# A change to a kernel

A Trainium2 kernel in raw Bass. Each change is traced through the code before it is run; then its result is given, and at the end why.

## The inputs

From the reference program:

~~~python
kernel_name = 'mk_conv_attn_hybrid_d2_conv_nchw128_r2_aab419'
~~~

The reference program's inputs, by name, type and shape:

~~~text
x: float32 [4, 64, 32, 32]
L0_conv_W_in_f: float32 [64, 256]
L0_conv_conv_w_f: float32 [128, 2]
L0_conv_conv_b_f: float32 [128]
L0_conv_W_x_f: float32 [128, 40]
L0_conv_W_dt_f: float32 [8, 128]
L0_conv_b_dt_f: float32 [128]
L0_conv_A_log_f: float32 [128, 16]
L0_conv_D_f: float32 [128]
L0_conv_W_out_f: float32 [128, 64]
L0_conv_W_in_b: float32 [64, 256]
L0_conv_conv_w_b: float32 [128, 2]
L0_conv_conv_b_b: float32 [128]
L0_conv_W_x_b: float32 [128, 40]
L0_conv_W_dt_b: float32 [8, 128]
L0_conv_b_dt_b: float32 [128]
L0_conv_A_log_b: float32 [128, 16]
L0_conv_D_b: float32 [128]
L0_conv_W_out_b: float32 [128, 64]
L0_conv_gn_gamma: float32 [64]
L0_conv_gn_beta: float32 [64]
L1_attn_Wq: float32 [64, 64]
L1_attn_Wk: float32 [64, 64]
L1_attn_Wv: float32 [64, 64]
L1_ffn_sigma: float32 [16]
L1_ffn_phi: float32 [2048, 16]
L1_ffn_M_u: float32 [4, 3, 64, 64]
L1_ffn_M_phi_plus: float32 [4, 16, 64, 64]
L1_ffn_M_phi_minus: float32 [4, 16, 64, 64]
L1_ffn_log_weights: float32 [4]
L1_ffn_gumbel: float32 [4]
~~~

## The kernel

This version passes the check below. Parts that the changes do not touch are left out, as marked.

~~~python
from contextlib import ExitStack
import concourse.bass as bass
from concourse import mybir
F32 = mybir.dt.float32
BF16 = mybir.dt.bfloat16
F32R = mybir.dt.float32r
ALU = mybir.AluOpType
ACT = mybir.ActivationFunctionType
AX = mybir.AxisListType
B = 4
C = 64
L = 1024
H = 512
D = 128
N = 16
R = 8
# ... lines 17 to 19 left out
DIRS = "fb"
DEEP = 4
PAIR = 2
Y_LAG = 3
TILES = L // 128
SPANS = TILES // 2
SPAN = 2 * 128
EXPERTS = 4
# ... lines 28 to 34 left out
A_LOG_MAX = 60.0
PARTS = 3
BC = 2 * N
# ... lines 38 to 43 stand in the diff
    engine.wait_ge(semaphore, count)
class Shared:
    pass
def attention_tensors(nc, ctx):
    def sb(name, shape, dt=F32):
        return ctx.enter_context(nc.sbuf_tensor(name, shape, dt))
    a = Shared()
    a.ident = sb("ident", [128, 128])
# ... lines 52 to 68 left out
def norm_tensors(nc, ctx):
    def sb(name, shape, dt=F32):
        return ctx.enter_context(nc.sbuf_tensor(name, shape, dt))
    g = Shared()
    g.cols = sb("gn_cols", [C, 2])
# ... lines 74 to 119 left out
def norm_silu(nc, act, g, b):
    act.wait_ge(g.ready, b + 1)
    nc.scalar.activation(g.mixed[:, :], g.mixed[:, :], ACT.Silu, scale=g.gn[:, 4:5],
                         bias=g.gn[:, 5:6]).then_inc(g.act_ready, 1)
TOKEN_NORM = 5
def center_tokens(nc, dve, semaphore, count, v, cen, sq, small, lo=0, hi=TILES):
# ... lines 126 to 135 left out
def mamba_stage(nc, ins, a, g, e, x1):
    with ExitStack() as ctx:
        def sb(name, shape, dt=F32):
            return ctx.enter_context(nc.sbuf_tensor(name, shape, dt))
        def sem(name):
            return ctx.enter_context(nc.semaphore(name))
# ... lines 142 to 149 left out
        a_log = [p[:, DT_ROW + R + C:DT_ROW + R + C + N] for p in packed_inner]
        cols = [p[:, DT_ROW + R + C + N:] for p in packed_inner]
        w_dt = [sb(f"w_dt_{d}", [128, D]) for d in DIRS]
        a_neg = [sb(f"a_neg_{d}", [D, N]) for d in DIRS]
        ident = a.ident
# ... lines 155 to 200 stand in the diff
            @block.sync
            def _(sp):
                src = ins["x"].rearrange("b c t -> c b t")
                def load_x(lo, hi, done):
                    sp.dma_start(x_pair[0:C, lo:hi, 0:L], src[:, lo:hi, :]).then_inc(done, 16)
                    sp.dma_start(x_pair[C:, lo:hi, 1:], src[:, lo:hi, :]).then_inc(done, 16)
                sp.dma_start(packed_in[0][:, :, :], ins["packed_in_f"]).then_inc(first_in[0], 16)
                load_x(0, 1, first_in[0])
                for i, d in enumerate(DIRS):
                    if i:
                        sp.dma_start(packed_in[i][:, :, :], ins[f"packed_in_{d}"]).then_inc(first_in[i], 16)
                    sp.dma_start(packed_inner[i][:, :], ins[f"packed_inner_{d}"]).then_inc(weights_in, 16)
                    sp.dma_start(w_dt[i][DT_ROW:DT_ROW + R, :], ins[f"W_dt_{d}"]).then_inc(weights_in, 16)
# ... lines 214 to 216 left out
                sp.dma_start(x1[:, (B - 1) * L:], ins["x"][B - 1]).then_inc(a.weights_in, 16)
                for w, name in ((a.wq, "Wq"), (a.wk, "Wk")):
                    for j in range(2):
                        sp.dma_start(w[:, j, :], ins[name]).then_inc(a.weights_in, 16)
                sp.dma_start(a.wv[:, :], ins["Wv"]).then_inc(a.weights_in, 16)
                for j, name in enumerate(("log_weights", "gumbel")):
                    sp.dma_start(e.logits[:, j, :], bass.AP(ins[name].tensor, 0, [[0, 128], [1, EXPERTS]])
                                 ).then_inc(e.logits_in, 16)
                sp.dma_start(e.sigma[:, :], bass.AP(ins["sigma"].tensor, 0, [[0, 128], [1, FILTERS]])
                             ).then_inc(e.logits_in, 16)
                def store_rows(u, i):
# ... lines 228 to 250 stand in the diff
                for i, part in enumerate(zeros):
                    nc.gpsimd.memset(part, 0.0).then_inc(consts, 1)
                    pool.wait_ge(consts, i + 1)
# ... lines 254 to 272 left out
                pool.wait_ge(e.logits_in, 16 * 3)
                nc.gpsimd.tensor_tensor(e.sigma4[:, :], e.sigma[:, :], e.quarter[:, :], ALU.pow).then_inc(e.softmax_ready, 1)
                def residual(b):
# ... lines 276 to 295 stand in the diff
                            if i == 1 and last and s == 5:
                                pool.wait_ge(ln_step, TOKEN_NORM)
                                nc.gpsimd.tensor_tensor(a.small[:, 2, :], a.small[:, 1, :], a.minus_half[:, :],
# ... lines 299 to 304 stand in the diff
                batch(B - 1, last=True)
            @block.tensor
            def _(pe):
                def project(i, b, w, done, ps=ps_w):
# ... lines 309 to 320 stand in the diff
                    for h, out in enumerate(halves(ps_w)):
                        mm = nc.tensor.matmul(out[0:DT_ROW + R, :], w_x[i], halves(xc[i])[h], start=True, stop=True)
                    mm.then_inc(xdb_ready, 1)
                def dt_in(u, i):
                    pe.wait_ge(dt_low_ready, u + 1)
                    for h, out in enumerate(halves(ps_w)):
# ... lines 327 to 343 stand in the diff
                                                  start=(i == 0), stop=(i == 1))
                    mm.then_inc(out_ready, 1)
                def batch(b, first=False, last=False):
                    for i in range(2):
                        u = 2 * b + i
                        for s in range(N):
# ... lines 350 to 374 stand in the diff
                        delta, parity = divmod(t, 2)
                        mm = nc.tensor.transpose(ps_w[:, t * C:(t + 1) * C],
                                                 x1[:, SPAN * delta + parity:SPAN * (delta + 1):2], ident[0:C, 0:C])
                    mm.then_inc(tok_psum, 1)
# ... lines 379 to 384 stand in the diff
                def queries_or_keys(w, done):
                    for h, out in enumerate(halves(ps_w)):
                        mm = nc.tensor.matmul(out, w[:, :, :].rearrange("d j e -> d (j e)"), xn_t[:, h * H:(h + 1) * H],
                                              start=True, stop=True)
                    mm.then_inc(done, 1)
# ... lines 390 to 402 left out
                first_attention = {2: tokens, 8: normed, 11: queries, 14: keys}
# ... lines 404 to 406 left out
                project(0, 0, w_conv[0][:, :], xp_ready)
                project(0, 0, w_gate[0], z_ready, ps=ps_y)
# ... lines 409 to 414 stand in the diff
                    batch(b)
                batch(B - 1, last=True)
                for k in range(2 * N - Y_LAG, 2 * N):
# ... lines 418 to 424 stand in the diff
                    act.wait_ge(z_ready, u + 1)
                    at_least(act, gate_ready, u)
# ... lines 427 to 433 stand in the diff
                    at_least(act, gated_ready, u - 1)
                    nc.scalar.activation(gate[i][:, :], z_raw[:, :], ACT.Silu).then_inc(gate_ready, 1)
                    if norm is not None:
                        norm_silu(nc, act, g, norm)
                    nc.scalar.preload_act_table_set("natural_log_exp_and_others")
                def norm_take(b):
                    act.wait_ge(out_ready, b + 1)
                    at_least(act, g.x1_ready, b)
                    nc.scalar.activation(mixed[:, :], ps_w[0:C, :], ACT.Copy).then_inc(g.mixed_ready, 1)
                def take_low(u, i):
                    act.wait_ge(xdb_ready, u + 1)
                    at_least(act, dt_psum_ready, u)
                    at_least(act, bc_out, 16 * u)
                    nc.scalar.activation(dt_low[BC_ROW:DT_ROW + R, :], ps_w[BC_ROW:DT_ROW + R, :],
# ... lines 448 to 454 stand in the diff
                    act.wait_ge(exp_ready, u + 2)
                    nc.scalar.activation(one_plus[:, :], soft[:, :], ACT.Identity, bias=1.0).then_inc(one_plus_ready, 1)
                    act.wait_ge(one_plus_ready, u + 1)
# ... lines 458 to 482 stand in the diff
                                    act.wait_ge(xnt_psum, 1)
                                    nc.scalar.activation(xn_t, ps_w[0:C, :], ACT.Copy).then_inc(xnt_ready, 1)
                                if s == 12:
                                    act.wait_ge(q_psum, 1)
                                    nc.scalar.activation(a.q_parts[:, :], ps_w[:, :], ACT.Copy,
                                                         scale=float(C) ** -0.5).then_inc(q_high_ready, 1)
                                if s == 15:
                                    act.wait_ge(k_psum, 1)
                                    nc.scalar.activation(a.k_high[:, :], ps_w[:, :], ACT.Copy).then_inc(k_high_ready, 1)
                                continue
                            if first and i == 0 and s == 1:
# ... lines 494 to 510 stand in the diff
                nc.scalar.activation(gate[0][:, :], ps_y[:, :], ACT.Silu).then_inc(gate_ready, 1)
                nc.scalar.preload_act_table_set("natural_log_exp_and_others")
                take_low(0, 0)
                act.wait_ge(a_log_ready, 2)
                for i in range(2):
                    last = nc.scalar.activation(a_neg[i][:, :], a_log[i], ACT.Exp)
# ... lines 517 to 526 stand in the diff
                batch(B - 1, last=True)
# ... lines 528 to 568 stand in the diff
                    center_tokens(nc, dve, ln_step, 0, a.tok, cen, sq, a.small)
                def norm_x():
                    dve.wait_ge(ln_rstd, 1)
                    nc.vector.tensor_tensor(xn, cen, a.small[:, 2, :].unsqueeze(2).to_broadcast([128, TILES, C]),
                                            ALU.mult).then_inc(xn_ready, 1)
                def split_q():
                    dve.wait_ge(q_high_ready, 1)
                    nc.vector.scalar_tensor_tensor(out=a.q_parts[C:, :], in0=ps_w[C:, :], scalar=float(C) ** -0.5,
                                                   in1=a.q_parts[C:, :].bitcast(F32), op0=ALU.mult,
                                                   op1=ALU.subtract).then_inc(q_ready, 1)
                    nc.vector.tensor_copy(a.q_row[0:C, :], a.q_parts[0:C, :].bitcast(F32)).then_inc(q_ready, 1)
                def split_k():
                    dve.wait_ge(k_high_ready, 1)
                    nc.vector.tensor_tensor(a.k_one[0:C, :], ps_w[0:C, :], a.k_high[0:C, :].bitcast(F32),
                                            ALU.subtract).then_inc(k_ready, 1)
                def take_values():
                    dve.wait_ge(v_psum, 1)
                    nc.vector.tensor_copy(a.v_one[:, :, 0:C], ps_w[:, 0:H].rearrange("p (i c) -> p i c", i=TILES)
                                          ).then_inc(v_ready, 1)
                first_attention = {4: center_x, 6: norm_x, 13: split_q}
# ... lines 589 to 622 stand in the diff
                dve.wait_ge(weights_in, WEIGHTS)
                for i in range(2):
                    nc.vector.tensor_scalar(a_log[i], a_log[i], A_LOG_MAX, None, ALU.min).then_inc(a_log_ready, 1)
                dve.wait_ge(first_in[1], FIRST[1])
                nc.vector.tensor_tensor(w_conv[1][:, :], w_in[1], taps[1], ALU.mult).then_inc(w_conv_ready, 1)
# ... lines 628 to 635 stand in the diff
                batch(B - 1, last=True)
# ... lines 637 to 643 stand in the diff
        def sb(name, shape, dt=F32):
            return ctx.enter_context(nc.sbuf_tensor(name, shape, dt))
        def sem(name):
            return ctx.enter_context(nc.semaphore(name))
        ident, tok, small = a.ident, a.tok, a.small
# ... lines 649 to 686 left out
        PIECES, BLOCKS_T = len(pieces), len(blocks)
        EARLY = TILES - 2
        def halves(t):
            return [t[:, h * H:(h + 1) * H] for h in range(L // H)]
# ... lines 691 to 695 left out
        with nc.Block() as block:
# ... lines 697 to 727 left out
            def _(pe):
# ... lines 729 to 820 left out
                def batch(b, first=False, last=False):
# ... lines 822 to 868 left out
            def _(act):
# ... lines 870 to 891 left out
                def row(b, d):
# ... lines 893 to 912 left out
                def batch(b, first=False, last=False):
                    if not last:
                        take_x(b + 1)
                    row(b, 0)
                    if not first:
                        keep_x2(b - 1)
                    at_least(act, tok_ready, b)
                    nc.scalar.activation(tok_res[:, :, :], tok[:, :, :], ACT.Copy).then_inc(tok_res_ready, 1)
                    if not last:
                        take_tokens(b + 1)
                    exp(b, 0, 0)
                    row(b, 1)
                    take_output(b, 0)
                    exp(b, 1, 0)
                    row(b, 2)
                    exp(b, 1, 1)
                    take_output(b, 1)
                    exp(b, 2, 0)
                    row(b, 3)
                    exp(b, 2, 1)
                    exp(b, 2, 2)
                    take_output(b, 2)
                    exp(b, 3, 0)
                    if not last:
                        take_normed(b + 1, 0)
                    exp(b, 3, 1)
                    if not first:
                        keep_u(b - 1)
                    exp(b, 3, 2)
                    if not last:
                        take_normed(b + 1, 1)
                    exp(b, 3, 3)
                    if not last:
                        take_qk(b + 1)
                    take_output(b, 3)
# ... lines 948 to 958 left out
            def _(dve):
                wide = [128, TILES, C]
# ... lines 961 to 1000 left out
                def maximum(b, d):
                    at_least(dve, row_psum, SPANS * (b - 1) + d + 1)
                    tiles = slice(2 * d, 2 * d + 2)
                    for c, (i, at, n) in enumerate(pieces):
# ... lines 1005 to 1009 left out
                        count = PIECES * b + c + 1
# ... lines 1011 to 1022 left out
                def output(b, d):
# ... lines 1024 to 1030 left out
                    for j in range(2):
                        last = nc.vector.scalar_tensor_tensor(out=tok2[:, 2 * d + j, :], in0=got[:, j, 0:C],
# ... lines 1033 to 1035 left out
                def batch(b, first=False, last=False):
                    maximum(b, 0)
                    if not first:
                        center_x2(b - 1)
                    maximum(b, 1)
                    maximum(b, 2)
                    maximum(b, 3)
                    output(b, 0)
                    if first:
                        norm_stats(nc, dve, g, B - 1)
                    if not last:
                        center_x(b + 1)
                    if first:
                        norm_scale(nc, dve, g, B - 1)
                    else:
                        norm_x2(b - 1)
                    if not last:
                        norm_x(b + 1)
                    output(b, 1)
                    output(b, 2)
                    if last:
                        center_x2(b, 3, 0, EARLY)
                    else:
                        split_qk(b + 1)
                    output(b, 3)
                    if not last:
                        take_values(b + 1)
# ... lines 1063 to 1070 left out
def weight_tensors(nc, ctx):
    def sb(name, shape, dt=F32):
        return ctx.enter_context(nc.sbuf_tensor(name, shape, dt))
# ... lines 1074 to 1087 left out
def expert_tensors(nc, ctx, e):
    def sb(name, shape, dt=F32):
        return ctx.enter_context(nc.sbuf_tensor(name, shape, dt))
# ... lines 1091 to 1115 left out
    for slot in range(2):
# ... lines 1117 to 1132 left out
def expert_weights(nc, dve, e):
# ... lines 1134 to 1145 left out
    at = 8 + EXPERTS - 1
# ... lines 1147 to 1156 left out
def weigh_and_sum(nc, pool, e):
    pool.wait_ge(e.wk_ready, EXPERTS)
    pool.wait_ge(e.weights_in, EXPERT_LOADS)
    done = 0
# ... lines 1161 to 1179 left out
def tap_blocks(nc, pool, e):
    done = 0
# ... lines 1182 to 1212 left out
def expert_stage(nc, ins, att, e, x2, u_all, u_high, u_low, out):
    HEAD_BANDS = [(0, 64, 3), (64, 128, 2)]
    HEAD = 128
# ... lines 1216 to 1219 left out
    with ExitStack() as ctx:
        def sb(name, shape, dt=F32):
            return ctx.enter_context(nc.sbuf_tensor(name, shape, dt))
        def sem(name):
            return ctx.enter_context(nc.semaphore(name))
# ... lines 1225 to 1248 left out
        with nc.Block() as block:
# ... lines 1250 to 1275 left out
            def _(pe):
# ... lines 1277 to 1283 left out
                def convolve(slot, q, source, at):
                    shift = source
                    hankel = e.hankel[slot]
                    row = H + 2
# ... lines 1288 to 1467 left out
~~~

## The check

Each version is built for the chip and then run in the instruction-level simulator with its race detector on. The run must end, and the outputs must be finite and agree with the reference within bounds. A version can fail by a data race, a semaphore race, a deadlock, NaN or inf, wrong values, a read of memory that it has not written, or a refusal by the build. The simulator fills memory that was never written with NaN and refuses most reads of bytes that still belong to an earlier tile. The race detector takes semaphore waits and drains, with what follows from them, as order. Queue order serves between TensorE's matmuls and transposes, except in the row-tile case below; on another engine it does not order a compute instruction's write after an earlier compute instruction's read, whatever the distance. It also counts as data races, when nothing orders them, two engines on one PSUM bank and 32-partition quadrant, reads included; two matmuls from different row tiles of one tiling mode into one bank and quadrant; and two Pool instructions in which different Q7 cores both read or both write the same 16 partitions, the cores being counted from each operand's start partition. A wait on an engine's compute instruction covers its earlier compute instructions. Most reads of SBUF or PSUM bytes last written under another tensor's name are refused, padding included.

## Change 1, to the kernel above

~~~diff
--- before.py
+++ after.py
@@ -38,6 +38,9 @@
 DT_ROW = PARTS * BC
 BC_ROW = DT_ROW - BC
 BC_DEEP = 4
+POOL_STATES = (2, 5, 9, 15)
+SHARE = len(POOL_STATES)
+SHARE_AHEAD = 3
 def at_least(engine, semaphore, count):
     if isinstance(count, int) and count <= 0:
         return
@@ -155,46 +158,60 @@
         xc = [sb(f"xc_{d}", [D, L]) for d in DIRS]
         gate = [sb(f"gate_{d}", [D, L]) for d in DIRS]
         dt = [sb(f"dt_{d}", [D, L]) for d in DIRS]
-        dtx = [sb(f"dtx_{d}", [D, L]) for d in DIRS]
+        dtx = sb("dtx", [D, L])
         bc_rows = nc.dram_tensor("bc_rows", (2, 2 * N, L), F32, kind="Internal").ap()
         gated = [sb(f"gated_{d}", [D, L]) for d in DIRS]
         z_raw = sb("z_raw", [D, L])
-        scratch = sb("scratch", [D, L])
         soft = sb("soft", [D, L])
+        rectified = sb("rectified", [D, L])
+        minus_ident = sb("minus_ident", [128, 128])
+        skip = [sb(f"skip_{d}", [D, D]) for d in DIRS]
         one_plus = sb("one_plus", [D, L])
         dt_low = sb("dt_low", [128, L])
         decay = [sb(f"decay_{i}", [D, L]) for i in range(DEEP)]
         hidden = [sb(f"hidden_{i}", [D, L]) for i in range(DEEP)]
-        bc_wide = [sb(f"bc_wide_{i}", [D, 2, L]) for i in range(BC_DEEP)]
+        b_wide = [sb(f"b_wide_{i}", [D, L]) for i in range(BC_DEEP)]
+        c_wide = [sb(f"c_wide_{i}", [D, L]) for i in range(BC_DEEP)]
+        drive = sb("drive", [D, L])
         prod = [sb(f"prod_{i}", [D, L]) for i in range(PAIR)]
         mixed = g.mixed
         xn_t = z_raw[0:C, :]
         cen, sq = (soft[:, j * H:(j + 1) * H].rearrange("p (i c) -> p i c", c=C) for j in range(2))
         xn = one_plus[:, 0:H].rearrange("p (i c) -> p i c", c=C)
-        ps_d = [ctx.enter_context(nc.psum_tensor(f"ps_d{i}", [128, L], F32)) for i in range(PAIR)]
+        ps_x = ctx.enter_context(nc.psum_tensor("ps_x", [128, L], F32))
+        ps_d = ctx.enter_context(nc.psum_tensor("ps_d", [128, L], F32))
         ps_y = ctx.enter_context(nc.psum_tensor("ps_y", [128, L], F32))
         ps_w = ctx.enter_context(nc.psum_tensor("ps_w", [128, L], F32))
         names = """weights_in x_in z_taken consts w_conv_ready a_ready bc_out
             decay_ready drive_ready hidden_ready prod_ready prod_summed xp_ready xc_ready
             z_ready gate_ready xdb_ready dt_low_ready
-            dt_psum_ready abs_ready exp_ready ln_ready relu_ready dt_ready dtx_ready y_taken gated_ready
-            out_ready a_log_ready one_plus_ready lost_ready tok_psum tok_ready ln_step ln_rstd xn_ready
+            dt_psum_ready abs_ready exp_ready ln_ready relu_ready dt_ready dtx_ready dtx_kept gated_ready
+            out_ready a_log_ready one_plus_ready minus_one_ready dt_summed share_ready diag_ready tok_psum tok_ready ln_step ln_rstd xn_ready
             xnt_psum xnt_ready q_psum q_high_ready q_ready k_psum k_high_ready k_ready v_psum v_ready"""
         (weights_in, x_in, z_taken, consts, w_conv_ready, a_ready, bc_out,
          decay_ready, drive_ready, hidden_ready, prod_ready, prod_summed, xp_ready, xc_ready,
          z_ready, gate_ready, xdb_ready, dt_low_ready,
-         dt_psum_ready, abs_ready, exp_ready, ln_ready, relu_ready, dt_ready, dtx_ready, y_taken,
-         gated_ready, out_ready, a_log_ready, one_plus_ready, lost_ready, tok_psum, tok_ready, ln_step,
+         dt_psum_ready, abs_ready, exp_ready, ln_ready, relu_ready, dt_ready, dtx_ready, dtx_kept,
+         gated_ready, out_ready, a_log_ready, one_plus_ready, minus_one_ready, dt_summed, share_ready, diag_ready,
+         tok_psum, tok_ready, ln_step,
          ln_rstd, xn_ready, xnt_psum, xnt_ready, q_psum, q_high_ready, q_ready, k_psum, k_high_ready,
          k_ready, v_psum, v_ready,
          ) = [sem(name) for name in names.split()]
         first_in = [sem(f"first_in_{d}") for d in DIRS]
-        bc_in = [sem(f"bc_in_{i}") for i in range(BC_DEEP)]
+        b_in = [sem(f"b_in_{i}") for i in range(BC_DEEP)]
+        c_in = [sem(f"c_in_{i}") for i in range(BC_DEEP)]
         FIRST = 16 * 3, 16
         WEIGHTS = 16 * (2 * 3 + 1)
         X_LOADS = 16 * 2
         CONSTS = 8
-        AHEAD = [[0], [1, 2], [3, 4]] + [[s + 2] for s in range(3, N - 2)] + [[], []]
+        AHEAD = 2
+        LAST_SHARE = POOL_STATES[1:2]
+        def shared(last):
+            return LAST_SHARE if last else POOL_STATES
+        def driven_before(u, s, last=False):
+            return (N - SHARE) * u + s - sum(p < s for p in shared(last))
+        def shared_before(u, s, last=False):
+            return SHARE * u + sum(p < s for p in shared(last))
         def halves(t):
             return [t[:, h * H:(h + 1) * H] for h in range(L // H)]
         with nc.Block() as block:
@@ -228,23 +245,33 @@
                     sp.wait_ge(dt_low_ready, u + 1)
                     at_least(sp, prod_ready, N * (u - 1))
                     sp.dma_start(bc_rows[i], dt_low[BC_ROW:BC_ROW + 2 * N, :]).then_inc(bc_out, 16)
-                def spread_rows(u, i, s):
-                    n, slot = u * N + s, s % BC_DEEP
-                    at_least(sp, prod_ready, n - BC_DEEP + 1)
-                    sp.dma_start(bc_wide[slot][:, :, :],
-                                 bass.AP(bc_rows.tensor, (i * 2 * N + s) * L, [[0, 128], [N * L, 2], [1, L]])
-                                 ).then_inc(bc_in[slot], 16)
-                def batch(b, last=False):
-                    for i in range(2):
-                        u = 2 * b + i
-                        sp.wait_ge(bc_out, 16 * (u + 1))
-                        for s in range(N):
-                            spread_rows(u, i, s)
-                            if s == 12 and not (last and i == 1):
-                                store_rows(u + 1, 1 - i)
+                def drive_done(u, s):
+                    if s in shared(u == 2 * B - 1):
+                        sp.wait_ge(share_ready, shared_before(u, s, u == 2 * B - 1) + 1)
+                    else:
+                        sp.wait_ge(drive_ready, driven_before(u, s, u == 2 * B - 1) + 1)
+                def spread(wide, row, done):
+                    sp.dma_start(wide[:, :], bass.AP(bc_rows.tensor, row * L, [[0, 128], [1, L]])).then_inc(done, 16)
+                def spread_b(u, i, s):
+                    if u or s >= BC_DEEP:
+                        drive_done(*divmod(u * N + s - BC_DEEP, N))
+                    spread(b_wide[s % BC_DEEP], i * 2 * N + s, b_in[s % BC_DEEP])
+                def spread_c(u, i, s):
+                    at_least(sp, prod_ready, u * N + s - BC_DEEP + 1)
+                    spread(c_wide[s % BC_DEEP], i * 2 * N + N + s, c_in[s % BC_DEEP])
+                def unit(u, i):
+                    sp.wait_ge(bc_out, 16 * (u + 1))
+                    for s in range(N):
+                        spread_b(u, i, s)
+                        if u or s:
+                            before, state = divmod(u * N + s - 1, N)
+                            spread_c(before, before % 2, state)
+                        if s == 12 and u < 2 * B - 1:
+                            store_rows(u + 1, 1 - i)
                 store_rows(0, 0)
-                for b in range(B):
-                    batch(b, last=b == B - 1)
+                for u in range(2 * B):
+                    unit(u, u % 2)
+                spread_c(2 * B - 1, 1, N - 1)
             @block.gpsimd
             def _(pool):
                 zeros = [x_pair[C:, :, 0:1], x_pair[0:C, :, L:], ident[:, :], g.stats[:, :]]
@@ -276,20 +303,26 @@
                     pool.wait_ge(g.act_ready, b + 1)
                     nc.gpsimd.tensor_tensor(x1[:, bass.ds(b * L, L)], mixed[:, :], x_flat[0:C, bass.ds(b * (L + 1), L)],
                                             ALU.add).then_inc(g.x1_ready, 1)
+                def share(u, s):
+                    pool.wait_ge(dtx_kept, u + 1)
+                    pool.wait_ge(b_in[s % BC_DEEP], 16 * (u * (N // BC_DEEP) + s // BC_DEEP + 1))
+                    nc.gpsimd.tensor_tensor(drive[:, :], dtx[:, :], b_wide[s % BC_DEEP][:, :], ALU.mult).then_inc(share_ready, 1)
                 def batch(b, first=False, last=False):
                     for i in range(2):
                         u = 2 * b + i
                         for s in range(N):
                             n, k = u * N + s, i * N + s
                             pool.wait_ge(hidden_ready, n + 1)
-                            if not (last and k == 2 * N - 1):
-                                pool.wait_ge(drive_ready, n + 2)
-                            pool.wait_ge(bc_in[s % BC_DEEP], 16 * (u * (N // BC_DEEP) + s // BC_DEEP + 1))
+                            pool.wait_ge(c_in[s % BC_DEEP], 16 * (u * (N // BC_DEEP) + s // BC_DEEP + 1))
                             at_least(pool, prod_summed, n - PAIR + 1)
                             nc.gpsimd.tensor_tensor(prod[k % PAIR][:, :], hidden[k % DEEP][:, :],
-                                                    bc_wide[s % BC_DEEP][:, 1, :], ALU.mult).then_inc(prod_ready, 1)
+                                                    c_wide[s % BC_DEEP][:, :], ALU.mult).then_inc(prod_ready, 1)
+                            if s + SHARE_AHEAD in shared(last and i == 1):
+                                share(u, s + SHARE_AHEAD)
+                            if s + SHARE_AHEAD - N in shared(last and i == 0) and not (last and i == 1):
+                                share(u + 1, s + SHARE_AHEAD - N)
                             if i == 1 and not first:
-                                if s == 1:
+                                if s == 2:
                                     norm_rstd(nc, pool, g, a.minus_half, b - 1)
                                 if s == 8:
                                     residual(b - 1)
@@ -299,6 +332,7 @@
                                                         ALU.pow).then_inc(ln_rstd, 1)
                 pool.wait_ge(first_in[0], FIRST[0])
                 pool.wait_ge(x_in, X_LOADS)
+                share(0, POOL_STATES[0])
                 batch(0, first=True)
                 with pool.Fori(1, B - 1) as b:
                     batch(b)
@@ -309,12 +343,14 @@
                     for h, out in enumerate(halves(ps)):
                         mm = nc.tensor.matmul(out, w, x_flat[:, bass.ds(b * (L + 1) + i + h * H, H)], start=True, stop=True)
                     mm.then_inc(done, 1)
+                def scanned(u, s):
+                    pe.wait_ge(hidden_ready, N * u + s + 1)
                 def gate_in(u, i, b):
-                    at_least(pe, g.mixed_ready, b - 1)
-                    at_least(pe, relu_ready, u)
+                    scanned(u - 1, POOL_STATES[0])
                     project(i, b, w_gate[i], z_ready)
                 def conv_in(u, i, b):
                     pe.wait_ge(z_taken, u)
+                    scanned(u - 1, POOL_STATES[1])
                     project(i, b, w_conv[i][:, :], xp_ready)
                 def low_rank(u, i):
                     pe.wait_ge(xc_ready, u + 1)
@@ -327,17 +363,32 @@
                         mm = nc.tensor.matmul(out, w_dt[i][DT_ROW:DT_ROW + R + 1, :],
                                               halves(dt_low)[h][DT_ROW:DT_ROW + R + 1, :], start=True, stop=True)
                     mm.then_inc(dt_psum_ready, 1)
+                def add_part(w, part, start=False, stop=False):
+                    for h, out in enumerate(halves(ps_w)):
+                        mm = nc.tensor.matmul(out, w[:, :], halves(part)[h], start=start, stop=stop)
+                    return mm
+                def softplus_low(u, i):
+                    pe.wait_ge(relu_ready, u + 1)
+                    pe.wait_ge(exp_ready, u + 2)
+                    add_part(ident, soft, start=True)
+                    add_part(ident, rectified)
+                def softplus_high(u, i):
+                    pe.wait_ge(minus_one_ready, u + 1)
+                    add_part(minus_ident, one_plus)
+                    pe.wait_ge(ln_ready, u + 1)
+                    add_part(ident, dt[i], stop=True).then_inc(dt_summed, 1)
                 def sum_states(n, k, u):
                     s = k % N
                     if s == 0:
-                        at_least(pe, y_taken, u)
+                        at_least(pe, gated_ready, u)
+                        for h, out in enumerate(halves(ps_y)):
+                            nc.tensor.matmul(out, skip[k // N][:, :], halves(xc[k // N])[h], start=True, stop=False)
                     pe.wait_ge(prod_ready, n + 1)
                     for h, out in enumerate(halves(ps_y)):
-                        mm = nc.tensor.matmul(out, ident[:, :], halves(prod[k % PAIR])[h], start=(s == 0), stop=(s == N - 1))
+                        mm = nc.tensor.matmul(out, ident[:, :], halves(prod[k % PAIR])[h], start=False, stop=(s == N - 1))
                     mm.then_inc(prod_summed, 1)
-                def out_product(b, at_relu):
+                def out_product(b):
                     pe.wait_ge(gated_ready, 2 * b + 2)
-                    at_least(pe, relu_ready, at_relu)
                     for h, out in enumerate(halves(ps_w)):
                         for i in range(2):
                             mm = nc.tensor.matmul(out[0:C, :], w_out[i], halves(gated[i])[h],
@@ -350,25 +401,31 @@
                             n, k = u * N + s, i * N + s
                             if not (first and k < Y_LAG):
                                 sum_states(n - Y_LAG, (k - Y_LAG) % (2 * N), u if s >= Y_LAG else u - 1)
+                            if i == 1 and s == 0 and not first:
+                                scanned(u - 1, POOL_STATES[-1])
+                                out_product(b - 1)
                             if not (last and i == 1):
                                 v, j, bv = u + 1, 1 - i, (b if i == 0 else b + 1)
-                                if s == 2:
+                                if s == 4:
                                     if first and i == 0:
                                         pe.wait_ge(first_in[1], FIRST[1])
                                         pe.wait_ge(w_conv_ready, 2)
                                     if first and i == 1:
                                         pe.wait_ge(x_in, X_LOADS)
                                     gate_in(v, j, bv)
-                                if s == 4:
+                                if s == 6:
                                     conv_in(v, j, bv)
-                                if s == 7:
+                                if s == 8:
                                     low_rank(v, j)
-                                if s == 11:
+                                if s == 10:
+                                    scanned(u, POOL_STATES[2])
                                     dt_in(v, j)
+                                if s == 12:
+                                    softplus_low(v, j)
+                                if s == 13:
+                                    softplus_high(v, j)
                             elif s in first_attention:
                                 first_attention[s]()
-                            if i == 0 and s == 15 and not first:
-                                out_product(b - 1, u + 2)
                 def tokens():
                     pe.wait_ge(g.mixed_ready, B - 1)
                     for t in range(TILES):
@@ -379,6 +436,7 @@
                 def normed():
                     pe.wait_ge(xn_ready, 1)
                     pe.wait_ge(tok_ready, 1)
+                    scanned(2 * B - 1, LAST_SHARE[-1])
                     for t in range(TILES):
                         mm = nc.tensor.transpose(ps_w[0:C, t * 128:(t + 1) * 128], xn[:, t, :], ident[:, :])
                     mm.then_inc(xnt_psum, 1)
@@ -409,6 +467,9 @@
                 pe.wait_ge(weights_in, WEIGHTS)
                 low_rank(0, 0)
                 dt_in(0, 0)
+                pe.wait_ge(diag_ready, 3)
+                softplus_low(0, 0)
+                softplus_high(0, 0)
                 pe.wait_ge(gate_ready, 1)
                 batch(0, first=True)
                 with pe.Fori(1, B - 1) as b:
@@ -418,7 +479,7 @@
                     sum_states(2 * N * (B - 1) + k, k, 2 * B - 1)
                 values()
                 pe.wait_ge(v_ready, 1)
-                out_product(B - 1, 2 * B)
+                out_product(B - 1)
             @block.scalar
             def _(act):
                 def take_z(u, i):
@@ -427,7 +488,8 @@
                     nc.scalar.activation(z_raw[:, :], ps_w[:, :], ACT.Copy).then_inc(z_taken, 1)
                 def silu_input(u, i):
                     act.wait_ge(xp_ready, u + 1)
-                    at_least(act, y_taken, u - 1)
+                    at_least(act, dtx_ready, u - 1)
+                    at_least(act, prod_summed, N * (u - 2) + 1)
                     nc.scalar.activation(xc[i][:, :], ps_w[:, :], ACT.Silu, bias=cols[i][:, 0:1]).then_inc(xc_ready, 1)
                 def silu_gate(u, i, norm=None):
                     act.wait_ge(z_taken, u)
@@ -448,7 +510,9 @@
                                          ACT.Copy).then_inc(dt_low_ready, 1)
                 def softplus_exp(u, i):
                     act.wait_ge(dt_psum_ready, u + 1)
+                    at_least(act, dt_summed, u)
                     nc.scalar.activation(soft[:, :], ps_w[:, :], ACT.Abs).then_inc(abs_ready, 1)
+                    nc.scalar.activation(rectified[:, :], ps_w[:, :], ACT.Relu).then_inc(relu_ready, 1)
                     act.wait_ge(abs_ready, u + 1)
                     nc.scalar.activation(soft[:, :], soft[:, :], ACT.Exp, scale=-1.0).then_inc(exp_ready, 1)
                 def softplus_ln(u, i):
@@ -458,25 +522,46 @@
                     at_least(act, decay_ready, N * (u - 1))
                     at_least(act, dtx_ready, u - 1)
                     nc.scalar.activation(dt[i][:, :], one_plus[:, :], ACT.Ln).then_inc(ln_ready, 1)
-                def decay_of(n, k, i, s):
+                    act.wait_ge(ln_ready, u + 1)
+                    nc.scalar.activation(one_plus[:, :], one_plus[:, :], ACT.Copy, bias=-1.0).then_inc(minus_one_ready, 1)
+                def take_dt(u, i):
+                    act.wait_ge(dt_summed, u + 1)
+                    nc.scalar.activation(dt[i][:, :], ps_w[:, :], ACT.Copy).then_inc(dt_ready, 1)
+                def keep_dtx(u):
+                    act.wait_ge(dtx_ready, u + 1)
+                    at_least(act, share_ready, SHARE * u)
+                    nc.scalar.activation(dtx[:, :], ps_x[:, :], ACT.Copy).then_inc(dtx_kept, 1)
+                def decay_of(u, i, s):
+                    n, k = u * N + s, i * N + s
+                    act.wait_ge(dt_ready, u + 1)
                     at_least(act, hidden_ready, n - DEEP + 1)
                     nc.scalar.activation(decay[k % DEEP][:, :], dt[i][:, :], ACT.Exp,
+                                         scale=a_neg[i][:, s:s + 1]).then_inc(decay_ready, 1)
+                def shared_decay_of(u, i, s, taken, count):
+                    at_least(act, taken, count)
+                    at_least(act, hidden_ready, u * N + s - 2)
+                    nc.scalar.activation(ps_w[:, :], dt[i][:, :], ACT.Exp,
                                          scale=a_neg[i][:, s:s + 1]).then_inc(decay_ready, 1)
                 def batch(b, first=False, last=False):
                     for i in range(2):
                         u = 2 * b + i
-                        act.wait_ge(dt_ready, u + 1)
+                        v, j = u + 1, 1 - i
+                        final = last and i == 1
                         for s in range(N):
-                            for t in AHEAD[s]:
-                                decay_of(u * N + t, i * N + t, i, t)
+                            t = s + AHEAD
+                            if t < N and t not in shared(final):
+                                decay_of(u, i, t)
+                            if t >= N and not final:
+                                decay_of(v, j, t - N)
                             if s == 0 and i == 1 and not first:
                                 norm_take(b - 1)
-                            if last and i == 1:
+                            if final:
                                 if s == 3:
                                     act.wait_ge(tok_psum, 1)
                                     nc.scalar.activation(a.tok[:, :, :].rearrange("p i c -> p (i c)"), ps_w[:, 0:H],
                                                          ACT.Copy).then_inc(tok_ready, 1)
-                                if s == 5:
+                                    shared_decay_of(u, i, LAST_SHARE[0], tok_ready, 1)
+                                if s == 6:
                                     norm_silu(nc, act, g, b - 1)
                                     nc.scalar.preload_act_table_set("natural_log_exp_and_others")
                                 if s == 9:
@@ -494,17 +579,29 @@
                                 act.wait_ge(e.w_step, 2)
                                 nc.scalar.activation(e.w[:, 2, :], e.w[:, 0, :], ACT.Exp,
                                                      bias=e.w[:, 1, 0:1]).then_inc(e.softmax_ready, 1)
-                            if s == 3:
-                                take_z(u + 1, 1 - i)
-                            if s == 5:
-                                silu_input(u + 1, 1 - i)
-                                silu_gate(u + 1, 1 - i, norm=(b - 1 if i == 1 and not first else None))
+                            if s == 4:
+                                take_z(v, j)
+                            if s == 6:
+                                silu_input(v, j)
+                                silu_gate(v, j, norm=(b - 1 if i == 1 and not first else None))
                             if s == 8:
-                                take_low(u + 1, 1 - i)
+                                take_low(v, j)
+                            if s == 10:
+                                softplus_exp(v, j)
                             if s == 11:
-                                softplus_exp(u + 1, 1 - i)
-                            if s == 12:
-                                softplus_ln(u + 1, 1 - i)
+                                softplus_ln(v, j)
+                            if s == 13:
+                                take_dt(v, j)
+                            if s == 0:
+                                shared_decay_of(u, i, POOL_STATES[0], g.mixed_ready, b if i == 1 else b - 1)
+                            if s == 4:
+                                shared_decay_of(u, i, POOL_STATES[1], z_taken, v)
+                            if s == 8:
+                                shared_decay_of(u, i, POOL_STATES[2], dt_low_ready, v + 1)
+                            if s == 13:
+                                shared_decay_of(u, i, POOL_STATES[3], dt_ready, v + 1)
+                            if s == N - 2:
+                                keep_dtx(v)
                 act.wait_ge(weights_in, WEIGHTS)
                 silu_input(0, 0)
                 act.wait_ge(z_ready, 1)
@@ -517,10 +614,14 @@
                 last.then_inc(exp_ready, 1)
                 softplus_exp(0, 0)
                 softplus_ln(0, 0)
+                take_dt(0, 0)
+                act.wait_ge(a_ready, 2)
+                for s in range(AHEAD):
+                    decay_of(0, 0, s)
+                keep_dtx(0)
                 act.wait_ge(consts, CONSTS)
                 nc.scalar.activation(a.ident_r[:, :], ident[:, :], ACT.Copy).then_inc(a.idents, 1)
                 nc.scalar.activation(a.ident_bf[:, :], ident[:, :], ACT.Copy).then_inc(a.idents, 1)
-                act.wait_ge(a_ready, 2)
                 batch(0, first=True)
                 with act.Fori(1, B - 1) as b:
                     batch(b)
@@ -528,41 +629,31 @@
                 norm_take(B - 1)
             @block.vector
             def _(dve):
-                def lost(u, i):
-                    dve.wait_ge(one_plus_ready, u + 1)
-                    at_least(dve, gated_ready, u - 1)
-                    nc.vector.scalar_tensor_tensor(out=scratch[:, :], in0=one_plus[:, :], scalar=-1.0, in1=soft[:, :],
-                                                   op0=ALU.add, op1=ALU.subtract).then_inc(lost_ready, 1)
-                def relu(u, i):
-                    dve.wait_ge(lost_ready, u + 1)
-                    nc.vector.scalar_tensor_tensor(out=scratch[:, :], in0=ps_w[:, :], scalar=0.0, in1=scratch[:, :],
-                                                   op0=ALU.max, op1=ALU.subtract).then_inc(relu_ready, 1)
-                def dt_sum(u, i):
-                    dve.wait_ge(ln_ready, u + 1)
-                    dve.wait_ge(relu_ready, u + 1)
-                    nc.vector.tensor_tensor(dt[i][:, :], scratch[:, :], dt[i][:, :], ALU.add).then_inc(dt_ready, 1)
                 def dt_x(u, i):
                     dve.wait_ge(dt_ready, u + 1)
-                    at_least(dve, drive_ready, N * (u - 1))
-                    nc.vector.tensor_tensor(dtx[i][:, :], dt[i][:, :], xc[i][:, :], ALU.mult).then_inc(dtx_ready, 1)
-                def take_y(u, i, last=False):
+                    at_least(dve, dtx_kept, u)
+                    nc.vector.tensor_tensor(ps_x[:, :], dt[i][:, :], xc[i][:, :], ALU.mult).then_inc(dtx_ready, 1)
+                def gate_of(u, i, b):
                     dve.wait_ge(prod_summed, N * (u + 1))
-                    if not last:
-                        dve.wait_ge(dt_ready, u + 2)
-                    nc.vector.scalar_tensor_tensor(out=scratch[:, :], in0=xc[i][:, :], scalar=cols[i][:, 1:2],
-                                                   in1=ps_y[:, :], op0=ALU.mult, op1=ALU.add).then_inc(y_taken, 1)
-                def drive_step(u, n, k, i):
-                    s = k % N
-                    dve.wait_ge(bc_in[s % BC_DEEP], 16 * (u * (N // BC_DEEP) + s // BC_DEEP + 1))
-                    nc.vector.tensor_tensor(ps_d[k % PAIR][:, :], dtx[i][:, :], bc_wide[s % BC_DEEP][:, 0, :],
-                                            ALU.mult).then_inc(drive_ready, 1)
-                def scan_step(n, k):
+                    dve.wait_ge(gate_ready, u + 1)
+                    at_least(dve, out_ready, b if i == 0 else b - 1)
+                    nc.vector.tensor_tensor(gated[i][:, :], ps_y[:, :], gate[i][:, :], ALU.mult).then_inc(gated_ready, 1)
+                def drive_step(u, s, final):
+                    at_least(dve, hidden_ready, u * N + s - ((s - 1) % N in shared(final and s)))
+                    dve.wait_ge(b_in[s % BC_DEEP], 16 * (u * (N // BC_DEEP) + s // BC_DEEP + 1))
+                    nc.vector.tensor_tensor(ps_d[:, :], ps_x[:, :], b_wide[s % BC_DEEP][:, :], ALU.mult).then_inc(drive_ready, 1)
+                def scan_step(u, i, s, final):
+                    n, k = u * N + s, i * N + s
                     dve.wait_ge(decay_ready, n + 1)
-                    dve.wait_ge(drive_ready, n + 1)
                     at_least(dve, prod_ready, n - DEEP + 1)
-                    order = slice(None) if k < N else slice(None, None, -1)
-                    nc.vector.tensor_tensor_scan(hidden[k % DEEP][:, order], decay[k % DEEP][:, order],
-                                                 ps_d[k % PAIR][:, order], 0.0, ALU.mult,
+                    order = slice(None) if i == 0 else slice(None, None, -1)
+                    if s in shared(final):
+                        dve.wait_ge(share_ready, shared_before(u, s, final) + 1)
+                        left, right = ps_w, drive
+                    else:
+                        dve.wait_ge(drive_ready, driven_before(u, s, final) + 1)
+                        left, right = decay[k % DEEP], ps_d
+                    nc.vector.tensor_tensor_scan(hidden[k % DEEP][:, order], left[:, order], right[:, order], 0.0, ALU.mult,
                                                  ALU.add).then_inc(hidden_ready, 1)
                 def center_x():
                     dve.wait_ge(tok_ready, 1)
@@ -589,34 +680,25 @@
                 def batch(b, first=False, last=False):
                     for i in range(2):
                         u = 2 * b + i
-                        dve.wait_ge(dtx_ready, u + 1)
+                        final = last and i == 1
+                        dve.wait_ge(dtx_kept, u + 1)
                         for s in range(N):
-                            n, k = u * N + s, i * N + s
-                            drive_step(u, n, k, i)
-                            scan_step(n, k)
-                            if not (first and i == 0):
+                            if s not in shared(final):
+                                drive_step(u, s, final)
+                            if s == N - 2 and not final:
+                                dt_x(u + 1, 1 - i)
+                            scan_step(u, i, s, final)
+                            if s == 1 and not (first and i == 0):
+                                gate_of(u - 1, 1 - i, b)
+                            if i == 1 and not first:
                                 if s == 2:
-                                    take_y(u - 1, 1 - i)
-                                if s == 3:
-                                    gate_of(u - 1, 1 - i, b)
-                            if i == 1 and not first:
-                                if s == 1:
                                     norm_stats(nc, dve, g, b - 1)
-                                if s == 3:
+                                if s == 4:
                                     norm_scale(nc, dve, g, b - 1)
                             if first and i == 0 and s in (0, 3):
                                 (expert_logits if s == 0 else expert_weights)(nc, dve, e)
-                            if last and i == 1:
-                                if s in first_attention:
-                                    first_attention[s]()
-                                continue
-                            for at, step in ((13, lost), (14, relu), (14, dt_sum), (15, dt_x)):
-                                if s == at:
-                                    step(u + 1, 1 - i)
-                def gate_of(u, i, b):
-                    dve.wait_ge(y_taken, u + 1)
-                    at_least(dve, out_ready, b if i == 0 else b - 1)
-                    nc.vector.tensor_tensor(gated[i][:, :], scratch[:, :], gate[i][:, :], ALU.mult).then_inc(gated_ready, 1)
+                            if final and s in first_attention:
+                                first_attention[s]()
                 dve.wait_ge(first_in[0], FIRST[0])
                 nc.vector.tensor_tensor(w_conv[0][:, :], w_in[0], taps[0], ALU.mult).then_inc(w_conv_ready, 1)
                 dve.wait_ge(consts, CONSTS)
@@ -628,8 +710,10 @@
                 dve.wait_ge(exp_ready, 1)
                 for i in range(2):
                     nc.vector.tensor_scalar(a_neg[i][:, :], a_neg[i][:, :], -1.0, None, ALU.mult).then_inc(a_ready, 1)
-                for step in (lost, relu, dt_sum, dt_x):
-                    step(0, 0)
+                nc.vector.tensor_scalar(minus_ident[:, :], ident[:, :], -1.0, None, ALU.mult).then_inc(diag_ready, 1)
+                for i in range(2):
+                    nc.vector.tensor_scalar(skip[i][:, :], ident[:, :], cols[i][:, 1:2], None, ALU.mult).then_inc(diag_ready, 1)
+                dt_x(0, 0)
                 batch(0, first=True)
                 with dve.Fori(1, B - 1) as b:
                     batch(b)
@@ -637,7 +721,6 @@
                 u = 2 * B - 1
                 split_k()
                 take_values()
-                take_y(u, 1, last=True)
                 gate_of(u, 1, B)
 def attention_stage(nc, ins, a, g, e, x1, x2, u_all, u_high, u_low):
     with ExitStack() as ctx:
~~~

### Trace

1. The diff, hunk by hunk.
 - Constants: POOL_STATES = (2, 5, 9, 15), SHARE = 4, SHARE_AHEAD = 3.
 - Tensors: one `dtx` and one `drive`; new `rectified`, `minus_ident`, `skip`; `scratch` removed; `bc_wide` split into `b_wide`/`c_wide`; PSUM is now ps_x, ps_d, ps_y, ps_w. Semaphores `dtx_kept`, `minus_one_ready`, `dt_summed`, `share_ready`, `diag_ready` and `c_in` are added; AHEAD = 2; helpers `shared`, `driven_before`, `shared_before`.
 - sync: B and C rows spread by separate DMAs, B slots freed by `drive_done`.
 - gpsimd: `share` computes the drive of four states into `drive`; `norm_rstd` moves to s == 2.
 - tensor: softplus summed in ps_w by identity matmuls, skip term in ps_y, new `scanned` waits, stage positions moved.
 - scalar: softplus pieces, `take_dt`, `keep_dtx`, `decay_of` with AHEAD, `shared_decay_of` writing ps_w.
 - vector: `dt_x` into ps_x, `gate_of` from ps_y, scans of shared states read ps_w and `drive`; startup makes `minus_ident` and `skip`.

2. Space and operands. Each PSUM tensor is [128, 1024] fp32 = 4096 bytes = 2 banks; four make 8 banks, the full 16 KiB, as before (2 ps_d, ps_y, ps_w). SBUF per partition: dtx −4096, scratch −4096, rectified +4096, drive +4096, minus_ident +512, skip +1024, the wide tensors equal; net +1536 bytes, with a total that cannot be formed. VectorE may take one PSUM tensor input: `drive_step` has ps_x and b_wide, `gate_of` ps_y and gate, the scan either ps_w with `drive` or decay with ps_d. Each has exactly one. The Pool `share` reads dtx, not ps_x, so GpSimd stays off PSUM.

3. Startup. Does it hang? ACT exponentiates a_neg (`exp_ready` 1); DVE waits that, negates, then makes three `diag_ready` increments. ACT's `softplus_exp(0, 0)` gives abs 1, relu 1, exp 2; PE has `diag_ready` 3, runs `softplus_low`. `softplus_ln` gives one_plus, ln, minus_one; PE `softplus_high` gives `dt_summed` 1; `take_dt` gives `dt_ready` 1. ACT emits decays 0 and 1, DVE `dt_x(0, 0)` gives `dtx_ready` 1, `keep_dtx(0)` gives `dtx_kept` 1. Every wait has its producer earlier on the other queue, so startup goes through.

4. SP slots. `spread_b` for step n waits drive n−4, taken from `share_ready` or `drive_ready`. For step 6, divmod gives (0, 2): shared, wait `share_ready` 1, posted by `share(0, 2)` issued before the Pool batch. For step 7: (0, 3), `driven_before` = 3 − 1 = 2, wait 3; drives 0, 1, 3 make 3. `spread_c(n)` waits prod n−4. Both reuses close.

5. `decay_ready`, the counter that the scan uses for both kinds of state. The scan does `dve.wait_ge(decay_ready, n + 1)`, which is right only if ACT posts decays in state order. Is it so? ACT's loop at each s first runs `if t < N and t not in shared(final): decay_of(u, i, t)` with t = s + 2, and only near its end the `shared_decay_of` calls. Unit 0:
 - startup: states 0, 1 → counts 1, 2.
 - s = 0: t = 2 is shared, skipped; then `shared_decay_of(... POOL_STATES[0] ...)` → count 3 is state 2. Correct.
 - s = 1: state 3 → 4. s = 2: state 4 → 5.
 - s = 3: t = 5 is shared, skipped, and no shared call stands at s == 3 in a non-final unit.
 - s = 4: t = 6 is posted at the top → count 6 is state 6. Then `take_z(v, j)`, then `shared_decay_of(u, i, POOL_STATES[1], z_taken, v)` → count 7 is state 5.
 So scan 5, n = 5, waits `decay_ready` 6, which decay 6 satisfies while state 5's decay is still to be written to ps_w.

6. Does anything else order scan 5 after the ACT write? Its other waits are `prod_ready` ≥ 2 and `share_ready` ≥ `shared_before(0, 5)` + 1 = 2. `share(0, 5)` needs `dtx_kept` 1 and `b_in[1]` 32; it is issued after prod 2. None descends from `shared_decay_of` of state 5. In the other direction that ACT write waits only `z_taken` 1 and `hidden_ready` ≥ 5 − 2 = 3, that is scans 0 to 2. DVE can run scans 3, 4, 5 with decays up to count 6. The ps_w read of scan 5 and the ACT write of ps_w have no path between them.

7. Could PE supply that path by accident? PE's `gate_in(1, 1, 0)` waits `hidden_ready` 3 and then writes ps_w with the z projection; `take_z` reads it. Scan 5 is ordered after neither: `z_ready` and `z_taken` are not waited for by DVE. So scan 5 also meets PE's write of the same banks and quadrants. The Trainium skill's PSUM page says that two engines on one bank and quadrant collide and that guards must come from semaphores.

8. Other states. State 9: s = 7 skips t = 9; s = 8 posts state 10 as count 10, then `take_low`, then state 9 as count 11. Scan 9 waits 10, the same defect. State 15: s = 13 skips t = 15, and its shared call stands at s == 13 with no t in between, so its count 16 is right. The final unit posts state 5 at s == 3 before state 6, so that one is right. The wait for scan 6, count 7, covers both 5 and 6, so the even neighbour is safe.

9. Remaining places, briefly. `keep_dtx` for the next unit waits `share_ready` ≥ SHARE · v, so old dtx is read before it is replaced; `drive` is rewritten by the next share after `hidden_ready` n+1 with n at least the preceding shared state (share 5 follows scan 2; share 9 follows scan 6; share 15 follows scan 12; the next unit's share 2 follows scan 15). Shares close. ps_d reuse is covered by the DVE wait `hidden_ready` in `drive_step`, minus one only after a shared state, which does not read ps_d.

10. Weighing. The counter mismatch at state 5 of the very first unit is met on every run of the detector, since the missing order is structural: a DVE read of ps_w against ACT and PE writes. Later wrong values would be a consequence. No earlier hang is found in startup or in steps 0 to 4, and no refusal is shown by the printed operands. The forecast is a data race on ps_w.

Verdict before the run: it fails with a data race (chance of passing: 4 in 100).

### Result

The version failed with a data race.

~~~text
PsumBankConflict: PSUM bank conflict (core 0): DVE READ(ps_w) and the earlier PE WRITE(ps_w) both use PSUM bank 6, partitions 0-31, and nothing orders them: the earlier instruction is PE instruction #23 and engine DVE is only synchronized with PE instructions through #20.
Prior Instruction I-1291 :  PE Matmult wait:S[hidden_ready]>=3 out=[dt.float32@ps_w_set:[[1024, 128], [1, 512]]] in=[dt.float32@x_pair_set+1:[[4100, 128], [1, 512]], dt.float32@packed_in_b_set+256:[[384, 128], [1, 128]]] start_tensor_calc=True stop_tensor_calc=True tile_size=(128, 128) tile_position=(0, 0) 
Current Instruction I-2560 : DVE TensorScalarPtr wait:S[share_ready]>=2 out=[dt.float32@hidden_1_set:[[1024, 128], [1, 1024]]] in=[dt.float32@ps_w_set:[[1024, 128], [1, 1024]], 0, dt.float32@drive_set:[[1024, 128], [1, 1024]]] op0=AluOpType.mult reverse0=False op1=AluOpType.add reverse1=False apply_transpose=False is_tensor_scalar_addr=False is_scalar_tensor_tensor=True is_tensor_tensor_scan=True negate_second_output=False  update:S[hidden_ready]++1
~~~

## Trying a fix

Step 5 found this fault: `scan_step` waits `decay_ready` 6 at state 5, but ACT posts state 6 first. In the message, DVE instruction I-2560 reads ps_w against PE I-1291, step 7's gate projection. Step 8's state 9 needs the same mend, and so does `dt_x`, which overwrites ps_x unordered after state 14's `drive_step` read.

~~~diff
--- before.py
+++ after.py
@@ -633,4 +633,5 @@
                     dve.wait_ge(dt_ready, u + 1)
                     at_least(dve, dtx_kept, u)
+                    at_least(dve, drive_ready, (N - SHARE) * u)
                     nc.vector.tensor_tensor(ps_x[:, :], dt[i][:, :], xc[i][:, :], ALU.mult).then_inc(dtx_ready, 1)
                 def gate_of(u, i, b):
@@ -645,5 +646,5 @@
                 def scan_step(u, i, s, final):
                     n, k = u * N + s, i * N + s
-                    dve.wait_ge(decay_ready, n + 1)
+                    dve.wait_ge(decay_ready, n + (2 if not final and s in POOL_STATES[1:3] else 1))
                     at_least(dve, prod_ready, n - DEEP + 1)
                     order = slice(None) if i == 0 else slice(None, None, -1)
~~~

Counts 7 and 11 now include the shared decays of states 5 and 9, whose ACT chain passes `z_taken` or `dt_low_ready` and so covers the PE writes. Their producers wait only for scans through 2 and 6, so no cycle appears. The `dt_x` wait of 12 per unit is met by state 14's drive, already issued. The main risk is a second hidden race in the many moved stages, or a left-out line that counts differently. Chance of passing: 77 in 100.

The patched version passed the check.

The run confirms the two edits together, in the simulator; the patched version was not run on a chip. It proves neither edit alone, nor that the `dt_x` wait was required. The patch cures the fault. Scans 5 and 9 wait for the posts they consume, and state 6's or 10's post stands earlier on ACT's queue, so no needless order is added. The mend of `dt_x` is not the same as that of states 5 and 9: it restores a wait on `drive_ready`. Moving `dt_x` behind `scan_step` of state 14, which already waits for that drive, would order it too.

## Why change 1 failed

The rule that decides the case: where one engine's compute instructions post a count, a wait for a count covers that many posts in the order in which they are made, whatever items they stand for. A wait for `n + 1` covers item n only if that item is among the first `n + 1` posts. Before the change ACT posted every decay in state order and into SBUF, so `n + 1` meant state n. In the printed lines VectorE read `ps_w` only in `relu` and, for the first attention, in `split_q`, `split_k` and `take_values`; no scan read it. PE's next gate projection waited for `relu_ready`.

The second hazard, mended in the same patch, follows the check's rule that a VectorE queue does not order a write after an earlier read. Before the change `dt_x` wrote one of two SBUF tensors behind a wait on `drive_ready`. The change moved its output to the single `ps_x` and left out that wait.

A chip would be harmed: scan 5 may read `ps_w` before its decay is there, and the Trainium skill's PSUM page says that unsynchronised engines on one bank and quadrant collide and mostly return wrong data.

The trace in hindsight. Step 5 decided it, step 7 named the very pair printed, and step 8 extended the defect to state 9; these hold.

The trace left out one hazard. In the failing version `dt_x` rewrites `ps_x` straight after `drive_step` of state 14 reads it; `dt_ready` and `dtx_kept` do not cover that read. By the stated rule, queue order does not serve there, so it is likely a second race. The patched version adds a wait for it and passes, but no run had the first mend without the second.

State 9 is in the same position: its wait was mended together with state 5's, so no run showed its race by itself.

To carry over. When a change lets one engine post some items of a counted sequence later than their index, list the posts in issue order and check that each wait for index + 1 still means that item. When a read and a later overwrite sit on one queue other than TensorE's, look for a wait that orders the overwrite after the read.
